# Graph-network kernel: last-pass block split, placement of the source scaling and chunk statistics, and order of the opening weight and input bounds

A Trainium2 kernel in raw Bass, reviewed for correctness before it was run.

## The reference

~~~python
import numpy as np
import jax
import jax.numpy as jnp
def _softmax(x, axis=-1):
    return jax.nn.softmax(x, axis=axis)
def _gelu(x):
    return jax.nn.gelu(x, approximate=True)
def _silu(x):
    return jax.nn.silu(x)
def _sigmoid(x):
    return jax.nn.sigmoid(x)
def _layernorm(x, axis=-1, eps=1e-05):
    m = jnp.mean(x, axis=axis, keepdims=True)
    v = jnp.var(x, axis=axis, keepdims=True)
    return (x - m) / jnp.sqrt(v + eps)
def _scatter_add(tgt, idx, src, axis=0):
    return tgt.at[idx].add(src)
def _segment_sum(src, seg, n):
    return jax.ops.segment_sum(src, seg, n)
kernel_name = 'mk_gnn_resnorm_d2_gnn_r32_5546b2'
def setup_inputs(seed: int=0):
    np.random.seed(seed)
    _w = jnp.asarray
    def _rec_inputs():
        import jax
        import jax.numpy as jnp
        _gk = jax.random.key(seed)
        x = -0.000202 + 1 * jax.random.normal(jax.random.fold_in(_gk, 1), (3125, 128), jnp.float32)
        _s = jax.random.randint(jax.random.fold_in(_gk, 2), (25000,), 0, 3125, jnp.int32)
        _d = jax.random.randint(jax.random.fold_in(_gk, 3), (25000,), 0, 3125, jnp.int32)
        _loop = jnp.arange(3125, dtype=jnp.int32)
        src = jnp.concatenate([_s, _d, _loop])
        dst = jnp.concatenate([_d, _s, _loop])
        _o = jnp.argsort(dst, stable=True)
        src = src[_o]
        dst = dst[_o]
        edge_type_8 = jax.random.randint(jax.random.fold_in(_gk, 12), (53125,), 0, 8, jnp.int32)
        return (x, src, dst, edge_type_8)
    x, src, dst, edge_type_8 = _rec_inputs()
    def _L0_gnn_setup():
        import jax, jax.numpy as jnp
        import numpy as np
        NUM_HEADS = 8
        NEG_SLOPE = 0.2
        def typed_linear(x, W, etype):
            out = jnp.zeros((x.shape[0], W.shape[2]), x.dtype)
            for t in range(W.shape[0]):
                out = out + jnp.where((etype == t)[:, None], x @ W[t], jnp.zeros((), x.dtype))
            return out
        key = jax.random.key(seed)
        ks = jax.random.split(key, 9)
        N, E, IN = (50000, 25000, 128)
        H, D = (NUM_HEADS, 16)
        HD = H * D
        T = 8
        s = 0.05
        return {'x': jax.random.normal(ks[0], (N, IN), jnp.float32), 'src': jax.random.randint(ks[1], (E,), 0, N), 'dst': jax.random.randint(ks[2], (E,), 0, N), 'etype': jax.random.randint(ks[3], (E,), 0, T), 'W_w': jax.random.normal(ks[4], (T, IN, HD), jnp.float32) * s, 'W_al': jax.random.normal(ks[5], (T, HD, HD), jnp.float32) * s, 'W_ar': jax.random.normal(ks[6], (T, HD, HD), jnp.float32) * s, 'W_res': jax.random.normal(ks[7], (IN, HD), jnp.float32) * s, 'b_res': jnp.zeros((HD,), jnp.float32)}
    _L0_gnn_all = _L0_gnn_setup()
    _L0_gnn_in = {k: v for k, v in _L0_gnn_all.items() if k in ('W_w', 'W_al', 'W_ar', 'W_res', 'b_res')}
    del _L0_gnn_all
    def _L1_gnn_setup():
        import jax, jax.numpy as jnp
        import numpy as np
        N_NODES = 3125
        N_EDGES = 18750
        D = 128
        EPS = 1e-05
        def _gcn_conv(x, src, dst, W, b, n_nodes):
            h = x @ W
            loops = jnp.arange(n_nodes, dtype=src.dtype)
            s = jnp.concatenate([src, loops])
            d = jnp.concatenate([dst, loops])
            deg = jax.ops.segment_sum(jnp.ones_like(d, dtype=h.dtype), d, num_segments=n_nodes)
            dis = jnp.where(deg > 0, jax.lax.rsqrt(deg), 0.0)
            norm = dis[s] * dis[d]
            msg = h[s] * norm[:, None]
            out = jax.ops.segment_sum(msg, d, num_segments=n_nodes)
            return out + b
        def _batch_norm(x, gamma, beta):
            mean = jnp.mean(x, axis=0)
            var = jnp.mean(jnp.square(x - mean), axis=0)
            return (x - mean) * jax.lax.rsqrt(var + EPS) * gamma + beta
        key = jax.random.key(seed)
        ks = jax.random.split(key, 16)
        glorot = lambda k, i, o: jax.random.normal(k, (i, o), jnp.float32) * np.sqrt(2.0 / (i + o))
        return {'x': jax.random.normal(ks[0], (N_NODES, D), jnp.float32), 'edge_src': jax.random.randint(ks[1], (N_EDGES,), 0, N_NODES, jnp.int32), 'edge_dst': jax.random.randint(ks[2], (N_EDGES,), 0, N_NODES, jnp.int32), 'W1': glorot(ks[3], D, D), 'b1': jnp.zeros((D,), jnp.float32), 'g1': jnp.ones((D,), jnp.float32), 'be1': jnp.zeros((D,), jnp.float32), 'W2': glorot(ks[4], D, D), 'b2': jnp.zeros((D,), jnp.float32), 'g2': jnp.ones((D,), jnp.float32), 'be2': jnp.zeros((D,), jnp.float32), 'W3': glorot(ks[5], D, D), 'b3': jnp.zeros((D,), jnp.float32)}
    _L1_gnn_all = _L1_gnn_setup()
    _L1_gnn_in = {k: v for k, v in _L1_gnn_all.items() if k in ('W1', 'b1', 'g1', 'be1', 'W2', 'b2', 'g2', 'be2', 'W3', 'b3')}
    del _L1_gnn_all
    return {'x': x, 'src': src, 'dst': dst, 'edge_type_8': edge_type_8, 'L0_gnn_W_w': _L0_gnn_in['W_w'], 'L0_gnn_W_al': _L0_gnn_in['W_al'], 'L0_gnn_W_ar': _L0_gnn_in['W_ar'], 'L0_gnn_W_res': _L0_gnn_in['W_res'], 'L0_gnn_b_res': _L0_gnn_in['b_res'], 'L1_gnn_W1': _L1_gnn_in['W1'], 'L1_gnn_b1': _L1_gnn_in['b1'], 'L1_gnn_g1': _L1_gnn_in['g1'], 'L1_gnn_be1': _L1_gnn_in['be1'], 'L1_gnn_W2': _L1_gnn_in['W2'], 'L1_gnn_b2': _L1_gnn_in['b2'], 'L1_gnn_g2': _L1_gnn_in['g2'], 'L1_gnn_be2': _L1_gnn_in['be2'], 'L1_gnn_W3': _L1_gnn_in['W3'], 'L1_gnn_b3': _L1_gnn_in['b3']}
def reference(x, src, dst, edge_type_8, L0_gnn_W_w, L0_gnn_W_al, L0_gnn_W_ar, L0_gnn_W_res, L0_gnn_b_res, L1_gnn_W1, L1_gnn_b1, L1_gnn_g1, L1_gnn_be1, L1_gnn_W2, L1_gnn_b2, L1_gnn_g2, L1_gnn_be2, L1_gnn_W3, L1_gnn_b3):
    import jax
    import jax.numpy as jnp
    def _L0_gnn_ref(x, src, dst, etype, W_w, W_al, W_ar, W_res, b_res):
        import jax, jax.numpy as jnp
        import numpy as np
        NUM_HEADS = 8
        NEG_SLOPE = 0.2
        def typed_linear(x, W, etype):
            out = jnp.zeros((x.shape[0], W.shape[2]), x.dtype)
            for t in range(W.shape[0]):
                out = out + jnp.where((etype == t)[:, None], x @ W[t], jnp.zeros((), x.dtype))
            return out
        N = x.shape[0]
        HD = W_w.shape[2]
        H = NUM_HEADS
        D = HD // H
        m = x[src]
        feat = typed_linear(m, W_w, etype)
        h = feat
        h_l = typed_linear(h, W_al, etype).reshape(-1, H, D).sum(-1)
        h_r = typed_linear(h, W_ar, etype).reshape(-1, H, D).sum(-1)
        att = jax.nn.leaky_relu(h_l + h_r, NEG_SLOPE)
        att_max = jax.ops.segment_max(att, dst, num_segments=N)
        att_exp = jnp.exp(att - att_max[dst])
        denom = jax.ops.segment_sum(att_exp, dst, num_segments=N)
        att = att_exp / denom[dst]
        alpha = jnp.einsum('ehd,eh->ed', h.reshape(-1, H, D), att)
        del alpha
        emb = jax.ops.segment_sum(h, dst, num_segments=N)
        out = emb + x @ W_res + b_res
        return jax.nn.elu(out)
    def _L1_gnn_ref(x, edge_src, edge_dst, W1, b1, g1, be1, W2, b2, g2, be2, W3, b3):
        import jax, jax.numpy as jnp
        import numpy as np
        N_NODES = 3125
        N_EDGES = 18750
        D = 128
        EPS = 1e-05
        def _gcn_conv(x, src, dst, W, b, n_nodes):
            h = x @ W
            loops = jnp.arange(n_nodes, dtype=src.dtype)
            s = jnp.concatenate([src, loops])
            d = jnp.concatenate([dst, loops])
            deg = jax.ops.segment_sum(jnp.ones_like(d, dtype=h.dtype), d, num_segments=n_nodes)
            dis = jnp.where(deg > 0, jax.lax.rsqrt(deg), 0.0)
            norm = dis[s] * dis[d]
            msg = h[s] * norm[:, None]
            out = jax.ops.segment_sum(msg, d, num_segments=n_nodes)
            return out + b
        def _batch_norm(x, gamma, beta):
            mean = jnp.mean(x, axis=0)
            var = jnp.mean(jnp.square(x - mean), axis=0)
            return (x - mean) * jax.lax.rsqrt(var + EPS) * gamma + beta
        n = x.shape[0]
        h = _gcn_conv(x, edge_src, edge_dst, W1, b1, n)
        h = jax.nn.relu(_batch_norm(h, g1, be1))
        h = _gcn_conv(h, edge_src, edge_dst, W2, b2, n)
        h = jax.nn.relu(_batch_norm(h, g2, be2))
        h = jax.nn.relu(_gcn_conv(h, edge_src, edge_dst, W3, b3, n))
        h = _gcn_conv(h, edge_src, edge_dst, W3, b3, n)
        return h
    x = _layernorm(x + _L0_gnn_ref(x, src, dst, edge_type_8, L0_gnn_W_w, L0_gnn_W_al, L0_gnn_W_ar, L0_gnn_W_res, L0_gnn_b_res), axis=-1)
    x = _layernorm(x + _L1_gnn_ref(x, src, dst, L1_gnn_W1, L1_gnn_b1, L1_gnn_g1, L1_gnn_be1, L1_gnn_W2, L1_gnn_b2, L1_gnn_g2, L1_gnn_be2, L1_gnn_W3, L1_gnn_b3), axis=-1)
    return x
_drawn_inputs = setup_inputs
def setup_inputs(seed=0):
    import zlib
    import numpy as np
    out = dict(_drawn_inputs(seed))
    spreads = {'L0_gnn_b_res': (0.0, 0.1),
     'L1_gnn_b1': (0.0, 2.0),
     'L1_gnn_g1': (1.0, 0.6),
     'L1_gnn_be1': (0.0, 2.0),
     'L1_gnn_b2': (0.0, 2.0),
     'L1_gnn_g2': (1.0, 0.2),
     'L1_gnn_be2': (0.0, 0.348),
     'L1_gnn_b3': (0.0, 0.1)}
    factors = {}
    for name, (base, spread) in spreads.items():
        noise = np.random.default_rng([zlib.crc32(name.encode()), seed]).standard_normal(out[name].shape)
        drawn = base * np.exp(spread * noise) if base else spread * noise
        out[name] = jnp.asarray(drawn.astype(out[name].dtype))
    for name, factor in factors.items():
        out[name] = (out[name] * factor).astype(out[name].dtype)
    return out
~~~

## The kernel before

This version passed the check below.

Parts that the change does not touch are left out, as marked.

~~~python
import concourse.bass as bass
from concourse import mybir
from contextlib import ExitStack, contextmanager
import numpy as np
F32 = mybir.dt.float32
F16 = mybir.dt.float16
I32 = mybir.dt.int32
ALU = mybir.AluOpType
ACT = mybir.ActivationFunctionType
AX = mybir.AxisListType
P = 128
N = 3125
F = 128
E = 53125
T = 8
EPS = 1e-5
NB = (N + P - 1) // P
LAST = N - (NB - 1) * P
NPAD = NB * P
KT = (E + P - 1) // P
KG = KT + NB + 1
EB = 4
ER = KT // EB
EW = EB * P
ETAIL = E - (ER - 1) * EW
CH = 448
NCH = 7
DW = NCH * CH
NOWHERE = 4095
RING = 4
ROUNDS = (NB - 1) // RING
TB = E // N
MARGIN = 5
GW = 16
GB = P // GW
NG = DW // GW
GH = NG // 2
GR = 32
GROWS = 12
GE = GR * GROWS
GT = GE // P
KW = NB * GW
CROWS = (KT * P + GE) // GR
NTHR = 9
GCODE = 1 << 16
KCODE = 1 << 7
PAD_EDGE = (NOWHERE // GW) * GCODE
TR = 3
TROUNDS = (NB - 1) // TR
BATCH = [(0, 5), (5, 9), (9, 13), (13, 17)]
OHS = 6
AHS = 4
S1 = 17
S2 = 21
def constants():
    c = np.zeros((P, 8 + NTHR + 2 * EB), np.float32)
    p = np.arange(ER)
    gb = (p * EW * N) // (E * GW) - 3
    c[:ER, 0] = EW
    c[ER - 1, 0] = ETAIL
    c[:LAST, 3] = 1
    for h in range(2):
        c[:GH, 1 + h] = GCODE * (GH * h + np.arange(GH))
    for m in range(NTHR):
        c[:ER, 8 + m] = GW * (gb + m)
    for b in range(EB):
        k = EB * p + b
        j, i = k // TB, k % TB
        low = i < MARGIN
        base = P * (j - low)
        width = np.where(low | (i >= TB - MARGIN), 2 * P, P)
        c[:ER, 8 + NTHR + b] = base
        c[:ER, 8 + NTHR + EB + b] = np.where(j == NB - 1, NOWHERE, base + width - 1)
    return c
def window_masks():
    gb = (np.arange(ER) * EW * N) // (E * GW) - 3
    g = np.arange(NG + 1)
    m = np.zeros((ER, NTHR + 1, NG + 1), np.float16)
    for k in range(NTHR):
        m[:, k] = g[None] == (gb + k)[:, None]
    m[:, NTHR] = g[None] >= (gb + NTHR)[:, None]
    return m.reshape(ER, -1)
class Chain:
# ... lines 84 to 90 left out
    def rounds(self, first, last, per):
        n0 = self.n
        with self.eng.Fori(first, last) as i:
            self.at = (i - first) * per if first else i * per
            yield i
# ... lines 96 to 98 left out
def build(nc, x, src, dst, etype, W_w, W_res, b_res, W1, b1, g1, be1, W2, b2, g2, be2, W3, b3, const, masks, out):
    ctx = ExitStack()
    with ctx:
        def sb(name, shape, dt):
            return ctx.enter_context(nc.sbuf_tensor(name, shape, dt))
        def sem(name):
            return ctx.enter_context(nc.semaphore(name))
        table = nc.dram_tensor("node_table", (NPAD, T * 2 * F), F16, kind="Internal").ap()
        table_rows = table.rearrange("n (t f) -> (n t) f", f=2 * F)
        res_dram = nc.dram_tensor("residual_rows", (NPAD, F), F32, kind="Internal").ap()
        y_dram = nc.dram_tensor("y_rows", (NPAD, F), F32, kind="Internal").ap()
        dis_dram = nc.dram_tensor("degree_roots", (NB, P), F32, kind="Internal").ap()
        x1_dram = nc.dram_tensor("x1_rows", (NPAD, F), F32, kind="Internal").ap()
        packed = nc.dram_tensor("packed_edges", (CROWS, GR), I32, kind="Internal").ap()
# ... lines 113 to 120 left out
        cols = sb("cols", [P, 7], F32)
        scl = sb("scl", [P, 16], F32)
        row_col = sb("row_col", [P, TB * NB], I32)
        rel_col = sb("rel_col", [P, KT], F32)
        lo_col = sb("lo_col", [P, GT, NG], F16)
        key_col = sb("key_col", [P, GT, NG], F16)
        disC = sb("disC", [P, NB], F32)
        dcc = sb("dcc", [P, NB], F32)
        small = sb("small", [P, 24], F32)
        vall = sb("vall", [P, 8], F32)
        flag = sb("flag", [P, 1], I32)
# ... lines 132 to 138 left out
        U = sb("U", [P, 8 * F], F32)
# ... lines 140 to 142 left out
        R = sb("R", [P, 6400], F32)
        S = R[:, 0:NPAD]
# ... lines 145 to 151 left out
        A = sb("A", [P, NB, DW], F16)
        Aflat = A[:, :, :].rearrange("p s d -> p (s d)")
        taken = [0]
        def early(n, dt=F32, parts=P):
# ... lines 156 to 158 left out
            return Aflat[0:parts, 2 * a:2 * (a + n)].bitcast(dt)
        Ww = early(T * F)
        bounds = early(1 + F)
        wtmp = early(3 * F)
        cst = early(8 + NTHR + 2 * EB)
# ... lines 164 to 198 left out
        acc = ctx.enter_context(nc.psum_tensor("acc", [P, NCH, 512], F32))
        pst = ctx.enter_context(nc.psum_tensor("pst", [P, 4, P], F32))
# ... lines 201 to 384 left out
        def general_pool(pool):
# ... lines 386 to 390 left out
            nc.gpsimd.iota(iota, pattern=[[1, DW]], base=0, channel_multiplier=0,
                           allow_small_or_imprecise_dtypes=True).then_inc(g_const, 1)
            agg_pool(pool, 1)
            for j in range(4):
# ... lines 395 to 397 left out
        def general_act(act):
# ... lines 399 to 424 left out
            for c in range(NCH):
                nc.scalar.activation(gS[:, chunk(c)], acc[:, c, 0:CH], ACT.Copy, scale=scl[:, 8:9]).then_inc(g_drain, 1)
            act.wait_ge(g_drain, 2 * NCH)
            first = copy_block(1, ACT.Copy)
# ... lines 429 to 468 left out
        def general_dve(dve):
# ... lines 470 to 481 left out
            def dis_block(c, i, b):
                dve.wait_ge(g_tr, RING + c + 1)
                nc.vector.tensor_copy(disC[:, bass.ds(c, 1)], pst[:, b % 2, 0:1]).then_inc(g_blk2, 1)
            over_blocks(dve, dis_block)
            agg_dve(dve, 1)
# ... lines 487 to 546 left out
        def general_pe(pe):
# ... lines 548 to 550 left out
            with pe.Fori(0, NB) as c:
# ... lines 552 to 555 left out
                nc.tensor.matmul(pst[:, 1, :], hb[:, 0, :], Wres[:], start=True, stop=False)
                nc.tensor.matmul(pst[:, 1, :], ones[0:1, :], bres[:], start=False, stop=True).then_inc(g_rm, 1)
            pe.wait_ge(g_ro, NB + 1)
            for j in range(2):
# ... lines 560 to 581 left out
            for j in range(4):
                def y_block(c, i, b):
                    pe.wait_ge(g_hb, NB * (2 + j) + c + 1)
                    pe.wait_ge(g_blk, NB * (j + 1) + c)
                    nc.tensor.matmul(pst[:, b % 2, :], hb[:, b, :], Wc[:, min(j, 2), :], start=True,
                                     stop=True).then_inc(g_tr, 1)
                over_blocks(pe, y_block)
                agg_pe(pe, 2 + j)
# ... lines 590 to 659 left out
        HALF = MARGIN
        L0B = 7 - 1
        NGR = (NB + 3) // 4
        NJ = 1 + (NB - 1) // 4
# ... lines 664 to 703 left out
        def quick_sp(sp):
# ... lines 705 to 727 left out
            sp.wait_ge(k_x1s, 16 * NB + 16)
            sp.dma_start(x1a, x1_dram[0:S1 * P, :].rearrange("(c p) f -> p c f", p=P)).then_inc(k_x1l, 16)
            sp.dma_start(x1b, x1_dram[S1 * P:NPAD, :].rearrange("(c p) f -> p c f", p=P)).then_inc(k_x1l, 16)
            for g in range(NGR):
                sp.wait_ge(k_fo, g + 1)
# ... lines 733 to 739 left out
        def quick_act(act):
# ... lines 741 to 749 left out
            def finish_roots(m):
                act.wait_ge(k_var, m + 1)
                nc.scalar.activation(sd[:, 0:1], mv[:, 0, 1:2], ACT.Sqrt, bias=eps[:], scale=1.0)
                nc.scalar.activation(sd[:, 1:2], small[:, 20:21], ACT.Sqrt).then_inc(k_sq, 1)
            def finish_turn(m):
                act.wait_ge(k_tx, m + 1)
# ... lines 756 to 762 left out
            def finish_y(m):
                act.wait_ge(k_y, m + 1)
                act.sem_inc(s_pass, 1)
                nc.scalar.activation(Yhl[:, bass.ds(m, 1), 0:F], acc[:, 5:6, 0:F], ACT.Copy,
                                     scale=dcc[:, bass.ds(m, 1)]).then_inc(k_yh, 1)
            def work(j, first, last):
                n = len(batches(last))
# ... lines 770 to 806 left out
            for q in range(1, 4):
# ... lines 808 to 810 left out
                def high(g, blocks):
                    act.wait_ge(k_jd, NJ * (q - 1) + g + 1)
                    act.sem_inc(s_pass, 1)
                    for k, n in enumerate(blocks):
                        v = nc.scalar.activation(Yhl[:, bass.ds(n, 1), 0:F], pst[:, k:k + 1, :], ACT.Copy,
                                                 scale=dcc[:, bass.ds(n, 1)])
                    v.then_inc(k_jh, 1)
                def four(g):
                    return [4 * g - 3 + k for k in range(4)]
                if q < 3:
# ... lines 821 to 824 left out
                apply(1, slice(F, F + 512), U[:, 0:512])
                act.wait_ge(k_dcc, q)
                high(0, [0])
                with act.Fori(1, NJ - 1) as g:
                    high(g, four(g))
                    apply(g + 1, bass.ds((4 * g + 1) * F, 512), U[:, 0:512])
                high(NJ - 1, four(NJ - 1))
                if q < 2:
                    act.wait_ge(k_bv, q + 1)
# ... lines 834 to 848 left out
            def with_bias(g):
# ... lines 850 to 853 left out
                nc.scalar.activation(U[:, (g % 2) * 512:(g % 2) * 512 + w], S[:, 512 * g:512 * g + w], ACT.Identity,
                                     bias=cols[:, 6:7], scale=1.0).then_inc(k_fa, 1)
            act.wait_ge(k_jd, NJ * 3)
            act.wait_ge(k_x1s, 16 * NB + 16)
            with_bias(0)
# ... lines 859 to 866 left out
        def quick_dve(dve, vq):
# ... lines 868 to 871 left out
            def finish_z(m, bk):
                dve.wait_ge(k_acc, m + 1)
                dve.wait_ge(k_ro, m + 1)
                stt(w4t, acc[:, bank(bk), 0:F], scl[:, 8:9], rs1[:], ALU.mult, ALU.add)
                vq.step(nc.vector.tensor_scalar(small[:, 20:21], acc[:, bank(bk), F:F + 1], 1.0, None, ALU.add))
                stt(w3t, w4t, 0.0, xs1, ALU.max, ALU.add)
                nc.vector.tensor_scalar(w1t, w4t, 0.0, None, ALU.min).then_inc(k_z, 1)
            def finish_stats(m):
# ... lines 880 to 884 left out
            def finish_x1(m):
                dve.wait_ge(k_sq, m + 1)
                vq.step(nc.vector.reciprocal(sd[:, 2:4], sd[:, 0:2]))
                if isinstance(m, int) and m == NB - 1:
                    vq.step(nc.vector.tensor_tensor(sd[:, 3:4], sd[:, 3:4], valid[:], ALU.mult))
                nc.vector.tensor_scalar(disC[:, bass.ds(m, 1)], sd[:, 3:4], 1.0, None, ALU.mult)
                nc.vector.tensor_scalar(dcc[:, bass.ds(m, 1)], sd[:, 3:4], scl[:, 1:2], None, ALU.mult)
                dve.wait_ge(k_x1s, 16 * m + 16)
                nc.vector.tensor_scalar(ob1, w3t, mv[:, 0, 0:1], sd[:, 2:3], ALU.subtract, ALU.mult).then_inc(k_ob, 1)
            def finish_low(m):
                dve.wait_ge(k_yh, m + 1)
                stt(Yhl[:, bass.ds(m, 1), F:2 * F].rearrange("p a f -> p (a f)"), acc[:, 5, 0:F],
                    dcc[:, bass.ds(m, 1)], Yhl[:, bass.ds(m, 1), 0:F].rearrange("p a f -> p (a f)"), ALU.mult,
                    ALU.subtract).then_inc(k_yl, 1)
            def work(j, first, last):
                n = len(batches(last))
                for q in range(n):
# ... lines 902 to 915 left out
                        finish_z(j - 1, bank_of(j + 1))
                    if not first and q == (1 if last else 2):
                        finish_stats(j - 1)
                    if not first and q == (1 if last else 3):
                        finish_x1(j - 1)
                    a, e = tiles_of(last, q)
                    for i in range(a, e):
                        if i >= OHS:
                            dve.wait_ge(k_pt, TB * j + i - OHS + 1)
                        elif not first:
                            before = max(t for t in range(TB) if t % OHS == i)
                            dve.wait_ge(k_pt, TB * (j - 1) + before + 1)
                        w = P if HALF <= i < TB - HALF else 2 * P
                        nc.vector.tensor_scalar(oh[:, i % OHS, 0:w], iota16[:, 0:w],
                                                rel_col[:, bass.ds(TB * j + i, 1)], None,
                                                ALU.is_equal).then_inc(k_oh, 1)
            work(0, True, False)
            work(1, False, False)
            with vq.rounds(2, NB - 1, 4) as j:
                work(j, False, False)
            work(NB - 1, False, True)
            finish_low(NB - 2)
            finish_z(NB - 1, bank_of(NB - 1))
            finish_stats(NB - 1)
            finish_x1(NB - 1)
            finish_low(NB - 1)
            vq.step(nc.vector.memset(S[:, DW:], 0.0))
            for q in range(4):
                if q:
                    if q == 3:
                        vq.step(nc.vector.reduce_max(small[:, 16:17], mx[:, 0:NCH], axis=AX.X))
                        vq.step(nc.vector.tensor_scalar(small[:, 16:17], small[:, 16:17], cols[:, 6:7], 0.0, ALU.add,
                                                        ALU.max))
                        vq.step(magnitude(wabs[:], Wc[:, 2, :]))
                        nc.vector.tensor_scalar(wabs[:], wabs[:], small[:, 16:17], 1.01, ALU.mult,
                                                ALU.mult).then_inc(k_mx, 1)
                        dve.wait_ge(k_mx, 2)
                        power_scale(vq, pst[:, 3:4, :], 4, 1)
                    nc.vector.tensor_scalar(dcc[:], disC[:], scl[:, q + 1:q + 2], None, ALU.mult).then_inc(k_dcc, 1)
                    def low(g, blocks):
                        dve.wait_ge(k_jh, NJ * (q - 1) + g + 1)
                        for k, n in enumerate(blocks):
                            v = stt(Yhl[:, bass.ds(n, 1), F:2 * F].rearrange("p a f -> p (a f)"), pst[:, k, :],
                                    dcc[:, bass.ds(n, 1)], Yhl[:, bass.ds(n, 1), 0:F].rearrange("p a f -> p (a f)"),
                                    ALU.mult, ALU.subtract)
                        v.then_inc(k_jf, 1)
                    low(0, [0])
                    with dve.Fori(1, NJ) as g:
                        low(g, [4 * g - 3 + k for k in range(4)])
                def stats(c):
                    w = min(N, (c + 1) * CH) - c * CH
                    dve.wait_ge(k_se, NCH * q + c + 1)
                    if q < 2:
                        return nc.vector.bn_stats(bst[:, c, :], S[:, c * CH:c * CH + w])
                    return nc.vector.reduce_max(mx[:, c:c + 1], S[:, c * CH:c * CH + w], axis=AX.X)
                def evacuate(c):
                    dve.wait_ge(k_ch, NCH * q + c + 1)
                    stt(S[:, chunk(c)], acc[:, c, 0:CH], scl[:, 9 + q:10 + q], disB[:, chunk(c)], ALU.mult,
                        ALU.mult).then_inc(k_se, 1)
                if q == 0:
                    dve.wait_ge(k_db, 16)
                if q < 3:
                    for c in range(NCH):
                        evacuate(c)
                        if c:
                            stats(c - 1)
                    vq.step(stats(NCH - 1))
                if q < 2:
                    nc.vector.bn_aggr(mv[:, 0, :], bst[:, 0:NCH, :].rearrange("p c s -> p (c s)")).then_inc(k_bv, 1)
                    dve.wait_ge(k_bs, q + 1)
                    b = cols[:, 3 * q:3 * q + 1]
                    nc.vector.tensor_tensor(mv[:, 0, 0:1], mv[:, 0, 0:1], b, ALU.add)
                    vq.step(nc.vector.reciprocal(sd[:, 1:2], sd[:, 0:1]))
                    nc.vector.tensor_tensor(mv[:, 0, 0:1], b, mv[:, 0, 0:1], ALU.subtract)
                    vq.step(nc.vector.tensor_tensor(gs[:, 0:1], sd[:, 1:2], cols[:, 3 * q + 1:3 * q + 2], ALU.mult))
                    stt(gs[:, 1:2], mv[:, 0, 0:1], gs[:, 0:1], cols[:, 3 * q + 2:3 * q + 3], ALU.mult,
                        ALU.add).then_inc(k_bn, 1)
            def scales(g):
                w = min(4, NB - 4 * g)
                dve.wait_ge(k_fs, g + 1)
                vq.step(nc.vector.reciprocal(sdf[:, g % 4, 0:w], sdf[:, g % 4, 0:w]))
                stt(nshift[:, g % 4, 0:w], mvf[:, g % 4, 0:w, 0], -1.0, sdf[:, g % 4, 0:w], ALU.mult,
                    ALU.mult).then_inc(k_fm, 1)
            def rows(g):
                w = min(4, NB - 4 * g)
                dve.wait_ge(k_ft, g + 1)
                if g >= 4:
                    dve.wait_ge(k_fo, g - 3)
                ps = pst if g % 2 else acc[:, 0, :].rearrange("p (c f) -> p c f", f=F)
                for c0, c1, x1v, off in ((4 * g, min(4 * g + w, S1), x1a, 0), (max(4 * g, S1), 4 * g + w, x1b, S1)):
                    if c0 < c1:
                        lo, hi = c0 - 4 * g, c1 - 4 * g
                        v = nc.vector.tensor_tensor(wf[:, g % 4, lo * F:hi * F].rearrange("p (c f) -> p c f", f=F),
                                                    ps[:, lo:hi, :], x1v[:, c0 - off:c1 - off, :], ALU.add)
# ... lines 1010 to 1027 left out
        def quick_pe(pe):
# ... lines 1029 to 1033 left out
            def residual_product(m):
                pe.wait_ge(k_rh, m + 1)
                nc.tensor.matmul(pst[:, 1, :], hbr, Wres[:], start=True, stop=False)
                nc.tensor.matmul(pst[:, 1, :], ones[0:1, :], bres[:], start=False, stop=True).then_inc(k_rm, 1)
            def finish_turn(m):
                pe.wait_ge(k_ob, m + 1)
                nc.tensor.transpose(acc[:, 4, 0:F], ob1, ident[:]).then_inc(k_tx, 1)
            def finish_y(m):
                pe.wait_ge(k_hbx, m + 1)
                pe.wait_ge(k_yl, m + 1)
                nc.tensor.matmul(acc[:, 5, 0:F], hb1, Wc[:, 0, :], start=True, stop=True).then_inc(k_y, 1)
            def work(j, first, last):
                for q in range(len(batches(last))):
                    for gi in (2 * q, 2 * q + 1):
                        if not (first and gi < 2):
                            pe.wait_ge(k_av, GB * j + gi - 1)
                        for e in range(GT):
                            t = GT * gi + e
                            pe.wait_ge(k_ao, GB * GT * j + t + 1)
                            nc.tensor.matmul(acc[:, 2 + gi % 2, 0:KW], aoh[:, t % AHS, 0:P],
                                             aoh[:, t % AHS, P:P + KW], start=(e == 0), stop=False).then_inc(k_pa, 1)
                        nc.tensor.matmul(acc[:, 2 + gi % 2, bass.ds(j * GW, GW)], ident16[:],
                                         ident16[:, GW * gi:GW * gi + GW], start=False, stop=True).then_inc(k_pg, 1)
                    if q == 3:
                        residual_product(j)
# ... lines 1059 to 1065 left out
                    for i in range(a, e):
# ... lines 1067 to 1073 left out
                        for n, (b, bk) in enumerate(halves):
# ... lines 1075 to 1080 left out
                            nc.tensor.matmul(acc[:, bank(bk), 0:F + 1], lhs, ghl[:, i, F:2 * F + 1], start=begins,
                                             stop=False)
                            v = nc.tensor.matmul(acc[:, bank(bk), 0:F], lhs, ghl[:, i, 0:F], start=False, stop=ends)
                            if ends:
                                v.then_inc(k_acc, 1)
# ... lines 1086 to 1093 left out
            def begin_last_chunk(blocks):
                for s in blocks:
                    for half in range(2):
                        nc.tensor.matmul(acc[:, NCH - 1, 0:CH], Yhl[:, s, half * F:(half + 1) * F],
                                         A[:, s, (NCH - 1) * CH:DW], start=(s == 0 and half == 0), stop=False)
            pe.wait_ge(k_av, NG)
            pe.wait_ge(k_yl, NB - 1)
            begin_last_chunk(range(0, 12))
            finish_turn(NB - 1)
            nc.tensor.transpose(pst[0:NB, 0, :], disC[:], ident[:]).then_inc(k_dt, 1)
            begin_last_chunk(range(12, S2))
            finish_y(NB - 1)
            pe.wait_ge(k_yl, NB + 1)
            for q in range(4):
                if q == 3:
                    pe.wait_ge(k_mx, 1)
                    nc.tensor.matmul(pst[:, 3, :], ones[:], wabs[:], start=True, stop=True).then_inc(k_mx, 1)
                if q:
                    pe.wait_ge(k_se, NCH * q)
                    pe.wait_ge(k_dcc, q)
                def job(g, operands):
                    pe.wait_ge(k_js, NJ * (q - 1) + g + 1)
                    for k, operand in enumerate(operands):
                        v = nc.tensor.matmul(pst[:, k, :], operand, Wc[:, min(q, 2), :], start=True, stop=True)
                    v.then_inc(k_jd, 1)
                four = [group_in(k) for k in range(4)]
                def add(s):
                    for half in range(2):
                        for c in range(NCH - (q == 0)):
                            if isinstance(s, int):
                                lhs, rhs = Yhl[:, s, half * F:(half + 1) * F], A[:, s, c * CH:(c + 1) * CH]
                            else:
                                lhs = Yhl[:, bass.ds(s, 1), half * F:(half + 1) * F].rearrange("p a f -> p (a f)")
                                rhs = A[:, bass.ds(s, 1), c * CH:(c + 1) * CH].rearrange("p a f -> p (a f)")
                            nc.tensor.matmul(acc[:, c, 0:CH], lhs, rhs, start=(isinstance(s, int) and half == 0),
                                             stop=False)
                if q:
                    job(0, [first_in])
                    pe.wait_ge(k_jf, NJ * (q - 1) + 1)
                    job(1, four)
                add(0)
                with pe.Fori(0, NJ - 2 - (q == 3)) as i:
                    if q:
                        pe.wait_ge(k_jf, NJ * (q - 1) + i + 2)
                        job(i + 2, four)
                    for k in range(4):
                        add(i * 4 + 1 + k)
                def finish_chunk(c, blocks, last=True):
                    out_, cols_ = (acc[:, c:c + 1, 0:CH], slice(c * CH, (c + 1) * CH)) if isinstance(c, int) else \
                        (acc[:, bass.ds(c, 1), 0:CH], bass.ds(c * CH, CH))
                    for s in blocks:
                        for half in range(2):
                            v = nc.tensor.matmul(out_, Yhl[:, s, half * F:(half + 1) * F], A[:, s, cols_],
                                                 start=False, stop=(s == NB - 1 and half == 1))
                    if last:
                        v.then_inc(k_ch, 1)
                if q < 3:
                    if q:
                        pe.wait_ge(k_jf, NJ * q)
                    with pe.Fori(0, NCH) as c:
                        finish_chunk(c, range(S2, NB))
            def turn_rows(g):
                w = min(4, NB - 4 * g)
                pe.wait_ge(k_fa, g + 1)
                if g >= 2:
                    pe.wait_ge(k_fv, g - 1)
                ps = pst if g % 2 else acc[:, 0, :].rearrange("p (c f) -> p c f", f=F)
                for k in range(w):
                    v = nc.tensor.transpose(ps[:, k, :], U[:, (g % 2) * 512 + k * F:(g % 2) * 512 + (k + 1) * F],
                                            ident[:])
                v.then_inc(k_ft, 1)
            pe.wait_ge(k_jf, NJ * 3 - 1)
            job(NJ - 1, four)
            finish_chunk(0, range(S1, S2), last=False)
            pe.wait_ge(k_jf, NJ * 3)
            finish_chunk(0, range(S2, NB))
            for c in range(1, NCH):
                finish_chunk(c, range(S1, NB))
                if c >= 2:
                    turn_rows(c - 2)
            for g in range(NCH - 2, NGR):
                turn_rows(g)
        def load_x(eng, c, b):
            rows = LAST if isinstance(c, int) and c == NB - 1 else P
            eng.dma_start(xs[0:rows, b, :], x[bass.ds(c * P, rows), :]).then_inc(s_xin[b], 16)
        @block.sync
        def _(sp):
            for b in range(TR):
                sp.sem_inc(s_tw[b], 16)
            half = NB // 2
            load_x(sp, 0, 0)
            sp.dma_start(x_all[:, 0:half, :], x[0:half * P, :].rearrange("(c p) f -> p c f", p=P)).then_inc(s_xa[0], 16)
            for b in range(1, TR):
                load_x(sp, b, b)
            sp.wait_ge(s_const, 1)
            full = (ER - 1) * EW
            for j, v in enumerate((dst, src, etype)):
                at = (1, 0, 2)[j]
                sp.dma_start(e_int[0:ER - 1, at, :], v[0:full].rearrange("(p e) -> p e", e=EW)).then_inc(s_e, 16)
                sp.dma_start(e_int[ER - 1:ER, at, 0:ETAIL], v[full:E].rearrange("(a e) -> a e", a=1)).then_inc(s_e, 16)
            sp.dma_start(n_next[0:ER - 2, :], dst[EW:full].rearrange("(p e) -> p e", e=EW)[:, 0:2]).then_inc(s_e, 16)
            sp.dma_start(n_next[ER - 2:ER - 1, :], dst[full:full + 2].rearrange("(p e) -> p e", e=2)).then_inc(s_e, 16)
            def store(c, i, b):
                sp.wait_ge(s_tlo, c + 1)
                sp.dma_start(table[blk(c), :], trow[:, b, :, :].rearrange("p t f -> p (t f)")).then_inc(s_tw[b], 16)
            def stores(first, last):
                with sp.Fori(first, last) as i:
                    for b in range(TR):
                        store(i * TR + b, i, b)
# ... lines 1203 to 1216 left out
        def _(pool):
# ... lines 1218 to 1232 left out
            nc.gpsimd.iota(dst_col[:, KT:KT + NB], pattern=[[P, NB]], base=0, channel_multiplier=1,
                           allow_small_or_imprecise_dtypes=True)
            nc.gpsimd.memset(src_col[:, KG - 1:KG], 0)
            nc.gpsimd.memset(dst_col[:, KG - 1:KG], float(NOWHERE))
            nc.gpsimd.memset(row_col[:, KT:], 0)
            nc.gpsimd.iota(iota16[:], pattern=[[1, KW]], base=0, channel_multiplier=0,
                           allow_small_or_imprecise_dtypes=True).then_inc(s_const, 1)
            pool.dma_start(Wres[:], W_res).then_inc(s_w1, 16)
            pool.dma_start(bres[:], b_res.rearrange("(a f) -> a f", a=1)).then_inc(s_w1, 16)
# ... lines 1242 to 1261 left out
        def _(act):
            act.dma_start(Ww.rearrange("k (t f) -> k t f", t=T), W_w.rearrange("t k f -> k t f")).then_inc(s_w, 16)
            half = NB // 2
            act.wait_ge(s_const, 1)
# ... lines 1266 to 1275 left out
            def high(c, i, b):
                act.wait_ge(s_mm1, c + 1)
                act.wait_ge(s_tw[b], 16 * i + 16)
                nc.scalar.activation(trow[:, b, :, 0:F],
                                     acc[:, 2 * b:2 * b + 2, :].rearrange("p a (u f) -> p (a u) f", f=F), ACT.Copy,
                                     scale=scl[:, 0:1]).then_inc(s_thi, 1)
            def turn_and_load(c, b):
                turned(c, b)
# ... lines 1284 to 1291 left out
            high(2, 0, 2)
            with act.Fori(1, TROUNDS - 2) as i:
                for b in range(TR):
                    turn_and_load(i * TR + b + 1, (b + 1) % TR)
# ... lines 1296 to 1306 left out
            for h in range(2):
                for col, bank in ((key_col, 4 + h), (lo_col, h)):
                    v = nc.scalar.copy(col[:, :, h * GH:(h + 1) * GH],
                                       acc[:, bank, 0:GT * GH].rearrange("p (e g) -> p e g", e=GT))
            v.then_inc(s_gc, 1)
            bad = unsorted(act)
            with act.If(bad == 0):
                quick_act(act)
            with act.Else():
                general_act(act)
        def stt(*a, **k):
            return nc.vector.scalar_tensor_tensor(*a, **k)
        def magnitude(o, i):
            return nc.vector.tensor_scalar(o.bitcast(I32), i.bitcast(I32), 0x7FFFFFFF, None, ALU.bitwise_and)
        @block.vector
        def _(dve):
            vq = Chain(dve, s_vq)
            d, n = e_int[0:ER, 1, :], e_int[0:ER, 0, :]
            ef = e_f[0:ER]
            tmp = e_tmp[0:ER]
            base = cst[0:ER, 8 + NTHR:8 + NTHR + EB]
            top = cst[0:ER, 8 + NTHR + EB:8 + NTHR + 2 * EB]
            def per_tile(v):
                return v.unsqueeze(2).to_broadcast([ER, EB, P])
            def as_tiles(v):
                return v.rearrange("p (b e) -> p b e", b=EB)
            half = NB // 2
            dve.wait_ge(s_xa[0], 16)
            nc.vector.tensor_reduce(small[:, 3:4], x_all[:, 0:half, :].rearrange("p c f -> p (c f)"), AX.X, ALU.max,
                                    apply_absolute_value=True)
            dve.wait_ge(s_xa[1], 32)
            vq.step(nc.vector.tensor_reduce(small[:, 4:5], x_all[:, half:NB, :].rearrange("p c f -> p (c f)"), AX.X,
                                            ALU.max, apply_absolute_value=True))
            nc.vector.tensor_tensor(bounds[:, 0:1], small[:, 3:4], small[:, 4:5], ALU.max)
            dve.wait_ge(s_w, 16)
            nc.vector.tensor_reduce(bounds[:, 1:1 + F], Ww.rearrange("k (t f) -> k f t", t=T), AX.X, ALU.max,
                                    apply_absolute_value=True).then_inc(s_bnd, 1)
            dve.wait_ge(s_const, 4)
            dve.wait_ge(s_e, 16 * 8)
            nc.vector.tensor_copy(ef[:, 0, :], n)
            vq.step(nc.vector.tensor_copy(ef[:, 1, :], d))
            dve.wait_ge(s_bnp, 1)
            vq.step(nc.vector.tensor_copy(small[:, 5:6], acc[:, 5, 0:1]))
            power_scale(vq, acc[:, 5:6, 1:1 + F], 0, 1, small[:, 5:6])
            dve.sem_inc(s_scl, 1)
            def threshold(m):
                return nc.vector.tensor_scalar(tmp, ef[:, 1, :], cst[0:ER, 8 + m:9 + m], None, ALU.is_lt, ALU.add,
                                               accum_out=cnt[0:ER, m:m + 1])
            def low(c, b):
                dve.wait_ge(s_thi, c + 1)
                stt(trow[:, b, :, F:2 * F], acc[:, 2 * b:2 * b + 2, :].rearrange("p a (u f) -> p (a u) f", f=F),
                    scl[:, 0:1], trow[:, b, :, 0:F], ALU.mult, ALU.subtract).then_inc(s_tlo, 1)
            dve.wait_ge(s_cst, 16 * 2)
            low(0, 0)
            vq.step(threshold(0))
            vq.step(threshold(1))
            vq.step(threshold(2))
            low(1, 1)
            vq.step(threshold(3))
            vq.step(threshold(4))
            low(2, 2)
            vq.step(threshold(5))
            vq.step(threshold(6))
            low(3, 0)
# ... lines 1371 to 1393 left out
            stt(ef[:, 2, :], n, float(T), e_int[0:ER, 2, :], ALU.mult, ALU.add).then_inc(s_ef, 1)
            stt(small[0:GH, 0:2], off_i[0:GH, 0:2], -float(GR), off_i[0:GH, 2:4], ALU.mult, ALU.add)
            with dve.Fori(3, TROUNDS - 3) as i:
                for b in range(TR):
                    low(i * TR + b, b)
# ... lines 1399 to 1401 left out
            vq.step(nc.vector.tensor_copy(d_next[0:ER], n_next[0:ER, 0:1]))
            vq.step(nc.vector.tensor_scalar(vall[0:GH, 6:8], small[0:GH, 0:2], float(GE), None, ALU.is_gt))
            vq.step(stt(tmp[:, 0:EW - 1], ef[:, 1, 0:EW - 1], 0.0, ef[:, 1, 1:EW], ALU.add, ALU.is_gt,
                        accum_out=vall[0:ER, 0:1]))
# ... lines 1406 to 1412 left out
            vq.step(stt(as_tiles(tmp), as_tiles(ef[:, 1, :]), 0.0, per_tile(top), ALU.add, ALU.is_gt,
                        accum_out=vall[0:ER, 5:6]))
            nc.vector.reduce_sum(small[:, 2:3], vall[:], axis=AX.X).then_inc(s_viol, 1)
            c += TR
            low(c, 0)
            dve.wait_ge(s_w1, 16 * 12)
            magnitude(wtmp[:], Wc[:, :, :].rearrange("p j f -> p (j f)"))
            for j in range(2):
                magnitude(small[:, 6 + j:7 + j], cols[:, 3 * j + 1:3 * j + 2])
                v = magnitude(small[:, 8 + j:9 + j], cols[:, 3 * j + 2:3 * j + 3])
            vq.step(v)
            vq.step(stt(small[:, 10:12], small[:, 6:8], 1.01 * N ** 0.5, small[:, 8:10], ALU.mult, ALU.add))
            nc.vector.tensor_scalar(wtmp[:, 0:F], wtmp[:, 0:F], 1.01 * F ** 0.5, None, ALU.mult)
            for j in range(2):
                w = wtmp[:, (1 + j) * F:(2 + j) * F]
                v = nc.vector.tensor_scalar(w, w, small[:, 10 + j:11 + j], None, ALU.mult)
            v.then_inc(s_bnd, 1)
            low(c + 1, 1)
            e, t, w = g_e[0:GH], g_t[0:GH], g_w[0:GH]
# ... lines 1432 to 1453 left out
        def _(pe):
# ... lines 1455 to 1471 left out
            turn_next(0, 0)
            pe.wait_ge(s_w, 16)
            products(0, 0)
            pe.wait_ge(s_const, 4)
            pe.wait_ge(s_bnd, 1)
            nc.tensor.matmul(acc[:, 5, 0:1 + F], ones[:], bounds[:], start=True, stop=True).then_inc(s_bnp, 1)
            turn_next(0, 1)
            products(1, 1)
# ... lines 1480 to 1512 left out
            pe.wait_ge(s_viol, 1)
            nc.tensor.matmul(acc[:, 6, 4:5], ones[:], small[:, 2:3], start=True, stop=True).then_inc(s_vsum, 1)
            pe.wait_ge(s_bnd, 2)
            nc.tensor.matmul(pst[:, 0:3, :].rearrange("p q f -> p (q f)"), ones[:], wtmp[:], start=True,
                             stop=True).then_inc(s_bnp, 1)
            pe.wait_ge(s_gk, 1)
            pe.wait_ge(s_tlo, NB)
# ... lines 1520 to 1531 left out
_INS = ["x", "src", "dst", "edge_type_8", "L0_gnn_W_w", "L0_gnn_W_res", "L0_gnn_b_res",
        "L1_gnn_W1", "L1_gnn_b1", "L1_gnn_g1", "L1_gnn_be1", "L1_gnn_W2", "L1_gnn_b2", "L1_gnn_g2", "L1_gnn_be2",
        "L1_gnn_W3", "L1_gnn_b3"]
def kernel(**inputs):
# ... lines 1536 to 1541 left out
    for name in _INS:
        a = _np.ascontiguousarray(inputs[name])
        arrays[f"in_{name}_dram"] = a
        args.append(nc.dram_tensor(f"in_{name}_dram", a.shape, _mybir.dt.from_np(a.dtype), kind="ExternalInput").ap())
    c = constants()
    arrays["const_dram"] = c
    args.append(nc.dram_tensor("const_dram", c.shape, _mybir.dt.float32, kind="ExternalInput").ap())
    m = window_masks()
    arrays["masks_dram"] = m
    args.append(nc.dram_tensor("masks_dram", m.shape, _mybir.dt.float16, kind="ExternalInput").ap())
    args.append(nc.dram_tensor("out_0_dram", (N, F), _mybir.dt.float32, kind="ExternalOutput").ap())
# ... lines 1553 to 1556 left out
~~~

## The change

The change shortens waits at the pass boundaries of the sorted-edge path. The per-source scale `dcc` for the next GCN layer is computed before the current layer is evacuated, and each chunk's statistics follow its evacuation directly. In the last pass the all-chunk loop covers 13 source blocks instead of 17. The remaining groups feed chunk 0 as they become ready, and the other chunks then finish one at a time. At the start of the kernel, the weight bound is reduced before the input bound.

~~~diff
--- before.py
+++ after.py
@@ -49,9 +49,9 @@
 TROUNDS = (NB - 1) // TR
 BATCH = [(0, 5), (5, 9), (9, 13), (13, 17)]
 OHS = 6
 AHS = 4
-S1 = 17
+S1 = 13
 S2 = 21
 def constants():
     c = np.zeros((P, 8 + NTHR + 2 * EB), np.float32)
     p = np.arange(ER)
@@ -939,8 +939,10 @@
             finish_stats(NB - 1)
             finish_x1(NB - 1)
             finish_low(NB - 1)
             vq.step(nc.vector.memset(S[:, DW:], 0.0))
+            def scale_sources(q):
+                nc.vector.tensor_scalar(dcc[:], disC[:], scl[:, q + 1:q + 2], None, ALU.mult).then_inc(k_dcc, 1)
             for q in range(4):
                 if q:
                     if q == 3:
                         vq.step(nc.vector.reduce_max(small[:, 16:17], mx[:, 0:NCH], axis=AX.X))
@@ -950,9 +952,9 @@
                         nc.vector.tensor_scalar(wabs[:], wabs[:], small[:, 16:17], 1.01, ALU.mult,
                                                 ALU.mult).then_inc(k_mx, 1)
                         dve.wait_ge(k_mx, 2)
                         power_scale(vq, pst[:, 3:4, :], 4, 1)
-                    nc.vector.tensor_scalar(dcc[:], disC[:], scl[:, q + 1:q + 2], None, ALU.mult).then_inc(k_dcc, 1)
+                        scale_sources(q)
                     def low(g, blocks):
                         dve.wait_ge(k_jh, NJ * (q - 1) + g + 1)
                         for k, n in enumerate(blocks):
                             v = stt(Yhl[:, bass.ds(n, 1), F:2 * F].rearrange("p a f -> p (a f)"), pst[:, k, :],
@@ -973,14 +975,15 @@
                     stt(S[:, chunk(c)], acc[:, c, 0:CH], scl[:, 9 + q:10 + q], disB[:, chunk(c)], ALU.mult,
                         ALU.mult).then_inc(k_se, 1)
                 if q == 0:
                     dve.wait_ge(k_db, 16)
+                if q < 2:
+                    scale_sources(q + 1)
                 if q < 3:
                     for c in range(NCH):
                         evacuate(c)
-                        if c:
-                            stats(c - 1)
-                    vq.step(stats(NCH - 1))
+                        v = stats(c)
+                    vq.step(v)
                 if q < 2:
                     nc.vector.bn_aggr(mv[:, 0, :], bst[:, 0:NCH, :].rearrange("p c s -> p (c s)")).then_inc(k_bv, 1)
                     dve.wait_ge(k_bs, q + 1)
                     b = cols[:, 3 * q:3 * q + 1]
@@ -1131,9 +1134,9 @@
                     job(0, [first_in])
                     pe.wait_ge(k_jf, NJ * (q - 1) + 1)
                     job(1, four)
                 add(0)
-                with pe.Fori(0, NJ - 2 - (q == 3)) as i:
+                with pe.Fori(0, ((S1 if q == 3 else S2) - 1) // 4) as i:
                     if q:
                         pe.wait_ge(k_jf, NJ * (q - 1) + i + 2)
                         job(i + 2, four)
                     for k in range(4):
@@ -1161,13 +1164,13 @@
                 for k in range(w):
                     v = nc.tensor.transpose(ps[:, k, :], U[:, (g % 2) * 512 + k * F:(g % 2) * 512 + (k + 1) * F],
                                             ident[:])
                 v.then_inc(k_ft, 1)
-            pe.wait_ge(k_jf, NJ * 3 - 1)
-            job(NJ - 1, four)
-            finish_chunk(0, range(S1, S2), last=False)
-            pe.wait_ge(k_jf, NJ * 3)
-            finish_chunk(0, range(S2, NB))
+            for g in range((S1 + 7) // 4, NJ + 1):
+                pe.wait_ge(k_jf, NJ * 2 + g)
+                if g < NJ:
+                    job(g, four)
+                finish_chunk(0, range(4 * g - 7, 4 * g - 3), last=(g == NJ))
             for c in range(1, NCH):
                 finish_chunk(c, range(S1, NB))
                 if c >= 2:
                     turn_rows(c - 2)
@@ -1330,18 +1333,18 @@
                 return v.unsqueeze(2).to_broadcast([ER, EB, P])
             def as_tiles(v):
                 return v.rearrange("p (b e) -> p b e", b=EB)
             half = NB // 2
+            dve.wait_ge(s_w, 16)
+            nc.vector.tensor_reduce(bounds[:, 1:1 + F], Ww.rearrange("k (t f) -> k f t", t=T), AX.X, ALU.max,
+                                    apply_absolute_value=True)
             dve.wait_ge(s_xa[0], 16)
             nc.vector.tensor_reduce(small[:, 3:4], x_all[:, 0:half, :].rearrange("p c f -> p (c f)"), AX.X, ALU.max,
                                     apply_absolute_value=True)
             dve.wait_ge(s_xa[1], 32)
             vq.step(nc.vector.tensor_reduce(small[:, 4:5], x_all[:, half:NB, :].rearrange("p c f -> p (c f)"), AX.X,
                                             ALU.max, apply_absolute_value=True))
-            nc.vector.tensor_tensor(bounds[:, 0:1], small[:, 3:4], small[:, 4:5], ALU.max)
-            dve.wait_ge(s_w, 16)
-            nc.vector.tensor_reduce(bounds[:, 1:1 + F], Ww.rearrange("k (t f) -> k f t", t=T), AX.X, ALU.max,
-                                    apply_absolute_value=True).then_inc(s_bnd, 1)
+            nc.vector.tensor_tensor(bounds[:, 0:1], small[:, 3:4], small[:, 4:5], ALU.max).then_inc(s_bnd, 1)
             dve.wait_ge(s_const, 4)
             dve.wait_ge(s_e, 16 * 8)
             nc.vector.tensor_copy(ef[:, 0, :], n)
             vq.step(nc.vector.tensor_copy(ef[:, 1, :], d))
~~~

## The check

The check is the build for the chip, then a run in the instruction-level simulator with its race detector on. The run must end, and the outputs must be finite and agree with the reference within bounds. The ways it can end:

A. it passes
B. a data race: two accesses to the same memory (SBUF, PSUM or DRAM) that nothing orders, a PSUM bank conflict among them
C. a semaphore race: a wait that different increments can meet, or an increment or clear that is not ordered with a wait and can change what the wait sees
D. deadlock or hang: instructions wait on each other for ever, whether the build finds the cycle, the simulator stops, or the run times out
E. NaN or inf turns up in an output or on the way
F. wrong values: finite, but they differ from the reference by more than the check allows
G. a read of memory that was never written or still holds another tile's data, or an access out of bounds
H. the build refuses the kernel: no space, an operand or instruction that the hardware rules do not allow, or a check of the builder such as low-precision accumulation
I. the chip stops the program with an error

## The review, before the run

**Last pass on the tensor engine.** The constants are NB = 25, NJ = 7, NCH = 7, S1 = 13 and S2 = 21.
- For q < 3 the loop count is (21-1)//4 = 5, the same as the old NJ-2.
- For q = 3 it is 3. `job(0)` and `job(1)` come first, the loop issues jobs 2, 3 and 4, and `add` covers blocks 0 to 12.
- The new tail runs g = 5, 6, 7. It waits for `k_jf` at 19, 20 and 21, issues jobs 5 and 6, and adds blocks 13–16, 17–20 and 21–24 to chunk 0.
- `low(g)` raises `k_jf` to 14+g+1 and covers blocks 4g-3 to 4g. So 19, 20 and 21 are exactly the signals for those three groups.
- Chunks 1 to 6 then take `range(13, 25)`. Every block enters every chunk once.
- `last=(g == NJ)` gives one `k_ch` for chunk 0, so the pass still makes seven.

**Cycle check.** `job(5)` needs `k_js` 20 from `apply(5)`. That follows `high(4)`, which needs `k_jd` 19 from `job(4)`, already issued. `job(6)` follows the same pattern. No cycle appears. Waiting for `k_jf` before each job also keeps `pst` from being overwritten while `high` or `low` still reads it.

**`dcc`.** `scale_sources(1)`, `(2)` and `(3)` make three `k_dcc` increments, which match `wait_ge(k_dcc, q)` on the scalar and tensor engines. The scale columns remain 2, 3 and 4.
- At q = 0 the earlier readers are finished. `finish_low(NB - 1)` waited for `k_yh`, and the stepped memset of `S[:, DW:]` drains the vector reads.
- At q = 1 the scalar reads are finished, because the last `low` waited for the seventh `k_jh`. The last vector reads of `dcc` are issued just before the write, with no wait between. This is write-after-read on one in-order engine. The Trainium skill's page "VectorE: DVE Perf Modes" warns of read-after-write there, because results land late; an earlier read does not have that problem. A strict detector could still object.
- At q = 3 the call still follows `power_scale`, so `pst[:, 3]` stays protected by the `k_dcc` wait.

**What the later `k_dcc` used to imply.** The tensor engine still waits for `k_se` at NCH*q before it overwrites `acc`, which covers all evacuations. `k_db` precedes those evacuations, so the degree-root read of `pst` is covered too. The scalar engine calls `apply(1, ...)` before its `k_dcc` wait, so that call never depended on it.

**Statistics.** `stats(c)` waits for `k_se` at NCH*q+c+1, which is `evacuate(c)`'s own increment. This orders the read of `S`. All seven chunks are reduced, and `vq.step(v)` covers the last one before `bn_aggr` or the later maximum.

**Opening bounds.** The weight reduce still waits for `s_w`. It is now issued before the input reduces, and the stepped second input reduce drains it. `s_bnd` rises on the write of `bounds[:, 0:1]`, so both parts of `bounds` are complete for the matmul. The second `s_bnd` increment is unchanged.

**The residual views.** `S1` also splits the `x1_dram` load: 13 blocks to `x1a` and 12 to `x1b`, formerly 17 and 8. `rows` handles the straddling group with `min` and `max`; group 3 takes block 12 from `x1a` and blocks 13–15 from `x1b`. The definitions of `x1a`, `x1b` and `wf` are not shown, nor is any earlier wait on the load.
- If they lie in consumed blocks of `A`, the visible signals still work. `k_jd` at 21 now follows all reads of blocks 0–12, though not of blocks 13–16.
- A fixed-size view would refuse the new shapes, and a view over blocks 13–16 would race.

**Numerics.** Operands and scales are the same. The block order within each accumulation is unchanged, with `start` only at block 0.

The place that deserves the least trust is the second use of `S1` for the residual buffers, followed by the unwaited overwrite of `dcc` at q = 1.

A 73%, B 11%, C 1%, D 2%, E 1%, F 4%, G 2%, H 5%, I 1%

Forecast: A

## The result

The version failed with a data race.

~~~text
RaceCondition: Single-core race (core 0)
WRITE(dcc) without proper synchronization with prior op READ(dcc) which is DVE instruction #2031, but this WRITE is only synchronized with DVE instructions through #2030.
Prior Instruction I-3624 : DVE TensorScalarPtr out=[dt.float16@Yhl_set:R[DVE_tmp_3622][[6400, 128], [1, 128]]] in=[dt.float32@pst_set:[[512, 128], [1, 128]], dt.float32@dcc_set:R[DVE_tmp_3627][[25, 128], [1, 1]], dt.float16@Yhl_set:R[DVE_tmp_3631][[6400, 128], [1, 128]]] op0=AluOpType.mult reverse0=False op1=AluOpType.subtract reverse1=False apply_transpose=False is_tensor_scalar_addr=False is_scalar_tensor_tensor=True is_tensor_tensor_scan=False negate_second_output=False 
Current Instruction I-3690 : DVE TensorScalarPtr out=[dt.float32@dcc_set:[[25, 128], [1, 25]]] in=[dt.float32@disC_set:[[25, 128], [1, 25]], dt.float32@scl_set+3:[[16, 128], [1, 1]]] op0=AluOpType.mult reverse0=False op1=AluOpType.bypass reverse1=False apply_transpose=False is_tensor_scalar_addr=False is_scalar_tensor_tensor=False is_tensor_tensor_scan=False negate_second_output=False  update:S[k_dcc]++1
~~~

## The repair

A later version passed the same check. Against the failing version:

~~~diff
--- before.py
+++ after.py
@@ -970,23 +970,23 @@
                     if q < 2:
                         return nc.vector.bn_stats(bst[:, c, :], S[:, c * CH:c * CH + w])
                     return nc.vector.reduce_max(mx[:, c:c + 1], S[:, c * CH:c * CH + w], axis=AX.X)
                 def evacuate(c):
                     dve.wait_ge(k_ch, NCH * q + c + 1)
                     stt(S[:, chunk(c)], acc[:, c, 0:CH], scl[:, 9 + q:10 + q], disB[:, chunk(c)], ALU.mult,
                         ALU.mult).then_inc(k_se, 1)
                 if q == 0:
                     dve.wait_ge(k_db, 16)
-                if q < 2:
-                    scale_sources(q + 1)
                 if q < 3:
                     for c in range(NCH):
                         evacuate(c)
+                        if c == 0 and q < 2:
+                            scale_sources(q + 1)
                         v = stats(c)
                     vq.step(v)
                 if q < 2:
                     nc.vector.bn_aggr(mv[:, 0, :], bst[:, 0:NCH, :].rearrange("p c s -> p (c s)")).then_inc(k_bv, 1)
                     dve.wait_ge(k_bs, q + 1)
                     b = cols[:, 3 * q:3 * q + 1]
                     nc.vector.tensor_tensor(mv[:, 0, 0:1], mv[:, 0, 0:1], b, ALU.add)
                     vq.step(nc.vector.reciprocal(sd[:, 1:2], sd[:, 0:1]))
                     nc.vector.tensor_tensor(mv[:, 0, 0:1], b, mv[:, 0, 0:1], ALU.subtract)
~~~

## Which parts matter

Each of these was run through the same check:

- only the part of the repair at lines 979 to 980 (from `if q < 2:`) of the failing version: deadlocked ("DeadlockException: Deadlock detected! / simulate(): machine quiescent with 6 timeline(s) still parked — deadlock: /   core 0 I-1522: parked on SemWait { wait: SyncWait { sync_type: semaphore, id: 211, ant_name: Some("k_dcc"), wait_mode: sem_ge_imm, wait_value: Some(1), wait_reg: None }, receive_overhead_ns: 4 }")
- only the part of the repair at lines 984 to 984 (from `v = stats(c)`) of the failing version: failed with a data race ("RaceCondition: Single-core race (core 0) / WRITE(dcc) without proper synchronization with prior op WRITE(dcc) which is DVE instruction #1989, but this WRITE is only synchronized with DVE instructions through #1988. / Prior Instruction I-3563 : DVE TensorScalarPtr wait:S[k_db]>=16 out=[dt.float32@dcc_set:[[25, 128], [1, 25]]] in=[dt.float32@disC_set:[[25, 128], [1, 25]], dt.float32@scl_set+2:[[16, 128], [1, 1]]] op0=AluOpType.mult reverse0=False op1=AluOpType.bypass reverse1=False apply_transpose=False is_tensor_scalar_addr=False is_scalar_tensor_tensor=F")

## Why

The fault is the new position of the scaling. The failing version has `if q < 2:` and `scale_sources(q + 1)` just before the evacuation loop. `scale_sources` overwrites all of `dcc`.

At q = 1 the vector engine's earlier work in the same pass is `low`. Its operations take `dcc[:, bass.ds(n, 1)]` as a per-partition scalar. From the last `low` to the overwrite there is no wait: the `k_db` wait is under `if q == 0`, and the first `k_ch` wait is inside `evacuate(0)`, later in the code.

The message matches. The current write uses `scl_set+3`, which is `scl[:, q + 1:q + 2]` with argument 2, so it is `scale_sources(2)` called at q = 1. The prior read writes `Yhl` at a register address and reads `pst` at offset zero, so it is the k = 0 operation of a `low` in the loop. It carries no update, because only the last of the four has `then_inc(k_jf, 1)`.

The limit #2030 also fits. At q = 1 the tensor engine's `wait_ge(k_jf, NJ * (q - 1) + i + 2)` at i = 4 asks for 6, the signal of `low(5)`. It then issues `job(6)`, which leads through `k_jd`, `high(6)` and `k_jh` to `low(6)`. The vector engine therefore has proof that `low(5)` finished, and none for `low(6)`. The reported read is taken to be the first operation of `low(6)`. The message does not print the trip, but this chain leaves only the operations of `low(6)` unproved.

The version before had the proof without naming it. It scaled at the start of the next pass, after the evacuations. `evacuate(0)` waits for `k_ch`, which the tensor engine raises only after `pe.wait_ge(k_jf, NJ * q)`. At q = 1 that is 7, the signal of `low(6)`. Moving the write ahead of `evacuate(0)` stepped over this.

The repair moves the call to just after `evacuate(0)`, with `if c == 0 and q < 2:`. At q = 1 the vector engine has by then waited for `k_ch` at 8, which follows `k_jf` at 7. The reads of `low(6)` are thereby proved complete. This is a real ordering through semaphores, so it cures the fault. It still issues the scaling ahead of the first chunk's statistics and six evacuations.

The two parts are one move, and neither passes alone.
- With only the removal, `k_dcc` has a single increment left, in the `q == 3` branch. In code order at q = 1, `act.wait_ge(k_dcc, q)` stands before `high(0, [0])`. The vector engine's `low(0, [0])` at q = 1 needs that `high`, and stands before the `q == 3` branch. The scalar engine waits on the vector engine and the vector engine on the scalar engine. The run reported a wait for `k_dcc` at 1. The message does not show whether I-1522 is the scalar or the tensor engine's wait.
- With only the insertion, `dcc` is written twice in one pass. The detector objected to the first write at q = 0, with `scl_set+2` and the `k_db` wait, as unordered with a later write. That run stopped there, so it says nothing of the read at q = 1.

The change of `S1`, the tail over g = 5 to 7, the statistics placed after each evacuation, and the reordered bounds all stay in the repaired version. They have nothing to do with this failure.

The failing run raised nothing for the q = 0 write. That is consistent with the stepped memset and the `k_db` wait before it.

## On a chip

Harm on a chip is not shown. The Trainium skill's page "VectorE: DVE Perf Modes" measures stale data between two instructions for a same-engine read after a write without a semaphore, and gives no measurement of one instruction's write after an earlier instruction's read. If the overwrite did overtake a read of `dcc`, some rows of `Yhl` would be formed with the wrong scale, and no measurement shown rules that out.

## The review in hindsight

The review found the exact spot, named it second in least trust, and wrote "A strict detector could still object", yet chose A with B at 11%. The step that went wrong was to pass from "This is write-after-read on one in-order engine", which is true, to "an earlier read does not have that problem". The stale data that the cited page measures between two instructions is read-after-write, and nothing shown exempts the other direction from the race detector, which is part of the check.

The code offered a plain test before any run. For q = 0 the review looked for a wait and named the stepped memset; for q = 1 it looked, found "no wait between", and excused it. Its list "What the later `k_dcc` used to imply" followed only the tensor and scalar engines. Following the vector engine's own wait for `k_ch`, back through `pe.wait_ge(k_jf, NJ * q)` to the last `low`, would have shown that the move went ahead of the waits that proved that `low` complete.

Its first-named doubt, the residual views under the new `S1`, was harmless: the repaired version keeps it and passes.

## What to carry to other kernels

When a write is moved earlier on an engine, list the waits it now precedes and ask which earlier accesses of the same buffer each of them proved complete. In these runs the detector reported a vector-engine write after a read, and a write after a write, as races where no semaphore path covered the earlier instruction. A wait that names another buffer, here `k_ch` for a PSUM chunk, can be the one that carries the ordering. When an access is seen to have no wait between it and an earlier one, count that as a finding.
